# A change to a kernel

A Trainium2 kernel in raw Bass. Each change is traced through the code before it is run; then its result is given, and at the end why.

## The inputs

From the reference program:

~~~python
kernel_name = 'mk_flamingo_gated_d2_seqx_r2_d05e49'
~~~

The reference program's inputs, by name, type and shape:

~~~text
x: float32 [2, 2048, 512]
ctx_1024: float32 [2, 77, 512]
mask_BxS2_bf0: bool [2, 77]
g_xattn: float32 [2]
g_ffn: float32 [2]
L0_xattn_W: float32 [512, 512]
L0_xattn_b: float32 [512]
L0_ffn_w_up: float32 [2048, 512]
L0_ffn_w_down: float32 [512, 2048]
L1_xattn_Wq: float32 [512, 512]
L1_xattn_bq: float32 [512]
L1_xattn_Wkv: float32 [512, 1024]
L1_xattn_bkv: float32 [1024]
L1_xattn_Wout: float32 [512, 512]
L1_xattn_bout: float32 [512]
L1_ffn_gate_w: float32 [2048, 512]
L1_ffn_up_w: float32 [2048, 512]
L1_ffn_down_w: float32 [512, 2048]
L1_ffn_s_in: float32 [1]
L1_ffn_s_in_down: float32 [1]
~~~

## The kernel

This version passes the check below. Parts that the changes do not touch are left out, as marked.

~~~python
import numpy as np
import concourse.bass as bass
from concourse import mybir
from contextlib import ExitStack
F32, F16, BF16, F8 = mybir.dt.float32, mybir.dt.float16, mybir.dt.bfloat16, mybir.dt.float8e4
U8, U16, U32 = mybir.dt.uint8, mybir.dt.uint16, mybir.dt.uint32
ALU = mybir.AluOpType
ACT = mybir.ActivationFunctionType
AX = mybir.AxisListType
P = 128
B, S, D = 2, 2048, 512
M = 77
F = 2048
KD = D // P
KF = F // P
TILES = 4
T = TILES * P
GROUPS = B * S // T
HEADS, HD = 16, 32
HC = P // HD
NC = HEADS // HC
BLOCK = 16
PIECES = F * D // (P * F)
LN_EPS, RMS_EPS = 1e-5, 1e-8
FP4_MAX, FP8_MAX = 6.0, 448.0
SHRINK = 2.0 ** -14
ROUND8 = 1.5 * 2.0 ** 20
FP4_PIECES = [(n, i) for n in range(3) for i in range(PIECES)]
QUANT_PARTS = 5
START1 = (0, 1, 6, 7)
STATS1_AT = {2: (2,), 3: (3,)}
NORM1_AT = 5
LATE_QUANT, LATE_DOWN, LATE_OUT = 2, (4, 5, 6, 7), 8
VAR2_AT = START1[-1] + 7
NORM2_AT = VAR2_AT + 2
T2_AT = NORM2_AT + 1
UPS_A = 8
UP_AT = {T2_AT + 2 + i: i for i in range(UPS_A)}
LAG_MX, LAG_S = 1, 5
LAG_V = LAG_S + 2
LAG_ON, LAG_OT, LAG_OTL, LAG_OUT, LAG_X3 = (LAG_V + i for i in (1, 2, 3, 4, 5))
VAR4_AT = NC + NC - 1 + LAG_X3 + 1
X4_STEPS = {VAR4_AT + 1: (0, 1), VAR4_AT + 2: (2,), VAR4_AT + 3: (3,), VAR4_AT + 4: (4,)}
STEPS = TILES * NC + LAG_X3
HE = HD + 1
PAIR_ROWS = (slice(0, P // 2), slice(P // 2, P))
OA = HEADS // 2
MXR = 80
CHUNKS = F // D
UP_SLOTS = TILES * CHUNKS
TILE_AT = (1, 6, 11, 16)
TANH_UNITS = 4
GU_AT = {TILE_AT[t] + n: 4 * t + n for t in range(TILES) for n in range(4)}
QUANT_SLOTS = [TILE_AT[t] + 4 for t in range(TILES - 1)]
UPS_AT = {0: (8,), 1: (9,), 2: (10,), 3: (11,), 5: (12, 13, 14, 15)}
FILL_AT = {
# ... lines 57 to 62 left out
SLOT_MS, SLOT_RS = {5: 0, 10: 1}, {6: 0, 10: 1}
# ... lines 64 to 66 left out
SLOT_Q = TILE_AT[-1] + 4
# ... lines 68 to 70 left out
LAST_QUANT_AT = {SLOT_Q: 0, SLOT_Q + 1: 1, SLOT_Q + 3: 2, SLOT_Q + 4: 3}
DOWN4_FIRST, DOWN4_LAST = {QUANT_SLOTS[1]: 0}, {QUANT_SLOTS[2]: 1, SLOT_Q: 2}
OUT4_AT = {TILE_AT[3] + 2: 1, SLOT_Q + NC: 2}
SLOTS = SLOT_Q + NC + 1
TAIL_PARTS = ((0, 1), (2,), (3,), (4,))
PREP_SLOTS = SLOT_STATS1
PREPS = [(m, q) for m in range(len(FP4_PIECES)) for q in range(2, QUANT_PARTS)]
PREP_AT = {s: PREPS[len(PREPS) * s // PREP_SLOTS:len(PREPS) * (s + 1) // PREP_SLOTS] for s in range(PREP_SLOTS)}
POOL_MS = {UPS_A + 5: 0, UP_SLOTS: 1}
HT_AFTER = {3: 0, 4: 1, 6: 2, 8: 3}
WT_AT = [16 * (TILES * min(m, 2 * PIECES) + max(m - 2 * PIECES, 0)) for m in range(len(FP4_PIECES) + 1)]
WT_DONE = WT_AT[-1]
RADD = bass.bass_isa.ReduceOp.add
RMAX = bass.bass_isa.ReduceOp.max
def build(nc, x, ctx_t, ctx_n, mask, gates, s_in_r, w0, w0_t, b0_c, w_up_t, w_dn_t, wq, bq_c, wkv, bk_c, mask_t,
          bv_r, wout, bout_r, gate_w, up_w, down_w, out):
    with ExitStack() as ctx:
        def sb(name, shape, dt):
            return ctx.enter_context(nc.sbuf_tensor(name, shape, dt))
# ... lines 90 to 112 left out
        def cols(name, n):
            return sb(name, [P, n], F32)
        gate_in, tg = cols("gate_in", 4), cols("tg", 4)
        s_in = cols("s_in", 2)
# ... lines 117 to 127 left out
        region = sb("region", [P, 2 * KF * T], F16)
        half = KF * T
        def f16_at(at, *dims):
            return region[:, at:at + dims[0] * dims[1]].rearrange("p (a b) -> p a b", a=dims[0])
        hn = [f16_at(i * 2 * F, 2, F) for i in range(2)]
        ht = [f16_at(half + i * 2 * F, 2, F).rearrange("p a (f t) -> p a f t", f=KF) for i in range(2)]
        stage_w = region[:, :].bitcast(F32)
        stage_dn = [w[:, :, :].rearrange("p k f -> p (k f)").bitcast(F32) for w in (w_gate, w_gup)]
        def f32_at(at, n):
            return region[:, at:at + 2 * n].bitcast(F32)
        qt = sb("qt", [P, 2 * NC, T], F16)
        p32 = f32_at(F, 2 * HC * P).rearrange("p (r n) -> p r n", r=2)
# ... lines 140 to 157 left out
        ve2, sdev = sb("ve2", [P, 2, TILES], F32), sb("sdev", [P, 2, TILES], F32)
        nm3 = sb("nm3", [P, 2, MXR], F32)
        rr3 = cols("rr3", HEADS)
        hid = sb("hid", [P, F], F32)
# ... lines 162 to 167 left out
        NB = F // BLOCK
# ... lines 169 to 173 left out
        NW = PIECES * NB
# ... lines 175 to 187 left out
        bank = [ctx.enter_context(nc.psum_tensor(f"bank{i}", [P, D], F32)) for i in range(8)]
        names = ("pool_step pool_const dve_step loaded_small loaded_w0 loaded_w0t loaded_b0 loaded_kv loaded_q "
                 "loaded_o loaded_up loaded_dn loaded_piece0 loaded_piece1 split wout_hi wout_lo ctx_psum ctx_done keys_hi keys_both tern_part tern_done wsum_all "
                 "wmax_part wmax_all piece_read piece_codes wt_done last_turn0 last_turn1 tanh_done").split()
        per = dict(xin=32, var1=2, var2=1, var3=1, var4=2, rstd1=2, rstd2=1, rstd3=1, rstd4=2,
                   xn1=4, xn2=4, xn3=4, tr1=4, tr2=4, tr3=4, xh1=4, xh2=4, xh3=4, xl1=4, xl2=4, xl3=4,
                   sc1=4, nm1=4, ex1=4, p1t=4, p1h=4, p1l=4, o1=4, x1=4,
                   up=16, g32=16, hh=16, hl=16, sq=16, ms=2, rms=2, ht_even=64, ht_odd=64, dn=4, x2=4,
                   qp=4, q32=4, qh=4, ql=8, sc3=16, nm3=16, nmc=4, nmt=4, mh=4, ml=4,
                   s3=16, p3=16, p3l=16, o3=16, on3=8, ott=4, oth=4, otl=4, out3=4, x3=4,
                   xq=2, xqt=32, gu=16, th=16, gate=16, hg=TANH_UNITS, hid=16, hq=4, hqt=64, dn4=4,
                   out4=4, stored=32)
        ahead = dict(stored=per["stored"])
        sm = {n: ctx.enter_context(nc.semaphore("p_" + n)) for n in names}
        sg = {n: ctx.enter_context(nc.semaphore("g_" + n)) for n in per}
        def tile_at(n, lag):
            t, c = divmod(n - lag, NC)
            return t if c == NC - 1 and 0 <= t < TILES else None
        def tile1_at(n, lag):
            return START1.index(n - lag) if n - lag in START1 else None
        def state_bank(stage, t):
            return bank[t % 2]
        o_parts = (bank[2][:, 0:OA * HE], bank[5][:, 0:OA * HE])
        def want_ht(eng, g, t):
            want(eng, ("ht_even", "ht_odd")[t % 2], g, 32 * (t // 2 + 1))
        def want(eng, name, g, k=None):
            eng.wait_ge(sg[name], g * per[name] + (per[name] if k is None else k) + ahead.get(name, 0))
        x_g_ap = x.rearrange("b (g t p) d -> g b p t d", t=TILES // B, p=P)
        out_g_ap = out.rearrange("b (g t p) d -> g b p t d", t=TILES // B, p=P)
        block = ctx.enter_context(nc.Block())
        @block.sync
        def _(sp):
            def load(dst, src, name):
                sp.dma_start(dst, src).then_inc(sm[name], 16)
            def load_x(g):
                for b in range(B):
                    sp.dma_start(xin[:, 2 * b:2 * b + 2, :], x_g_ap[g, b]).then_inc(sg["xin"], 16)
            def chunks(w, k):
                return w.rearrange("(k p) d -> p k d", k=k)
            def load_piece(dst, n, i, m):
                name = f"loaded_piece{m % 2}"
                w = (gate_w, up_w, down_w)[n]
                if n < 2:
                    load(dst.rearrange("p (c d) -> p c d", c=TILES),
                         w.rearrange("(c p) d -> p c d", p=P)[:, TILES * i:TILES * (i + 1), :], name)
                else:
                    load(dst, w[i * P:(i + 1) * P, :], name)
            load(ct.rearrange("p k (b m) -> p k b m", b=B), ctx_t.rearrange("(k p) b m -> p k b m", p=P), "loaded_w0t")
# ... lines 236 to 238 left out
            for dst, src in ((gate_in, gates), (s_in, s_in_r), (bq, bq_c), (bk, bk_c)):
                load(dst[:, :], src, "loaded_small")
            sp.sem_inc(sg["stored"], ahead["stored"])
            load(wkv_s, chunks(wkv, KD), "loaded_kv")
            load(x3[0:M, 0:2, :], ctx_n, "loaded_kv")
# ... lines 244 to 249 left out
            for i in range(2):
                load(stage_dn[i].rearrange("p (k d) -> p k d", k=KF // 2),
                     chunks(w_dn_t, KF)[:, i * KF // 2:(i + 1) * KF // 2, :], "loaded_dn")
            sp.wait_ge(sm["ctx_psum"], 3)
            load(stage_w.rearrange("p (k f) -> p k f", k=KD), chunks(w_up_t, KD), "loaded_up")
            load_x(0)
            sp.wait_ge(sm["split"], 1)
            for m, (n, i) in enumerate(FP4_PIECES):
                if m < 2:
                    sp.wait_ge(sm["ctx_done"], 2)
                else:
                    sp.wait_ge(sm["wmax_part"], m - 1)
                load_piece(piece_in[m % 2], n, i, m)
            def turn(m):
                n, i = FP4_PIECES[m]
                sp.wait_ge(sm["piece_codes"], m + 1)
                if n == 2:
                    sp.dma_start_transpose(w_down[:, :, i * P:(i + 1) * P], hq[:, :]).then_inc(sm["wt_done"], 16)
                else:
                    for t in range(TILES):
                        c = TILES * i + t
                        sp.dma_start_transpose((w_gate, w_gup)[n][:, :, c * P:(c + 1) * P],
                                               hq[:, t * D:(t + 1) * D]).then_inc(sm["wt_done"], 16)
            def turn_ht(g, t):
                done = ("ht_even", "ht_odd")[t % 2]
                for i, made in enumerate(("hh", "hl")):
                    want(sp, made, g, CHUNKS * (t + 1))
                    if t >= 2 and i == 0:
                        want(sp, "dn", g, t - 1)
                    sp.dma_start_transpose(ht[i][:, t % 2], hn[i][:, t % 2]).then_inc(sg[done], 16)
            for m, (n, i) in enumerate(FP4_PIECES):
                if m < 2:
                    sp.wait_ge(sm["wmax_part"], len(FP4_PIECES) - 1 + m)
                else:
                    sp.wait_ge(sm["piece_read"], m - 1)
                load_piece(piece_in[m % 2], n, i, m)
                if m >= 2:
                    turn(m - 2)
                if m in HT_AFTER:
                    turn_ht(0, HT_AFTER[m])
            for m in (-2, -1):
                turn(len(FP4_PIECES) + m)
            def turn_x(g, h):
                want(sp, "xq", g, h + 1)
                if h:
                    want(sp, "xqt", g, 16)
                sp.dma_start_transpose(xqt[:, 2 * h:2 * h + 2].rearrange("p t k c -> p (t k) c"),
                                       hq[:, 2 * h * D:2 * (h + 1) * D]).then_inc(sg["xqt"], 16)
            def turn_h(g, t):
                want(sp, "hq", g, t + 1)
                if t:
                    want(sp, "dn4", g, t)
                sp.dma_start_transpose(hqt[:, :, :], hq[:, :]).then_inc(sg["hqt"], 16)
            def turn_last(g, a):
                want(sp, "hq", g, TILES + a)
                want(sp, "gu", g)
                sp.dma_start_transpose(last_t[:, a * KF // 2:(a + 1) * KF // 2, :],
                                       hq[:, 2 * a * D:2 * (a + 1) * D]).then_inc(sm[f"last_turn{a}"], 16)
            def turns(g, g1):
                turn_x(g, 0)
                if g1 is not None:
                    turn_ht(g1, 0)
                    turn_ht(g1, 1)
                turn_x(g, 1)
                turn_h(g, 0)
                if g1 is not None:
                    turn_ht(g1, 2)
                    turn_ht(g1, 3)
                turn_h(g, 1)
                turn_h(g, 2)
                if g1 is not None:
                    turn_h(g, 3)
                else:
                    for a in range(2):
                        turn_last(g, a)
            for g in range(GROUPS):
                turns(g, g + 1 if g + 1 < GROUPS else None)
            want(sp, "stored", GROUPS - 1)
        @block.gpsimd
        def _(pool):
# ... lines 330 to 341 left out
            for i in (1, 0):
                if i == 0:
                    pool.wait_ge(sm["tern_part"], 3)
                eng.partition_all_reduce(red[:, i:i + 1], wsum[:, i:i + 1], P, RADD).then_inc(sm["wsum_all"], 1)
            def root(stage, g):
                want(pool, f"var{stage}", g)
                eng.tensor_tensor(rstd[:, 0, :], ve[:, 0, :], powers[:, 0, :], ALU.pow).then_inc(sg[f"rstd{stage}"], 1)
            def root1(g, a):
                want(pool, "var1", g, a + 1)
                ts = slice(2 * a, 2 * a + 2)
                eng.tensor_tensor(rstd[:, 0, ts], ve[:, 0, ts], powers[:, 0, ts], ALU.pow).then_inc(sg["rstd1"], 1)
            def root4(g, a):
                want(pool, "var4", g, a + 1)
                eng.tensor_tensor(rstd[:, 1, 2 * a:2 * a + 2], ve[:, 1, 2 * a:2 * a + 2], powers[:, 0, 0:2],
                                  ALU.pow).then_inc(sg["rstd4"], 1)
            def low3(g, m):
                want(pool, "p3", g, m + 1)
                eng.tensor_tensor(pt3[1][0:M, m % 2, :], p32[0:M, m % 2, :], pt3[0][0:M, m % 2, :],
                                  ALU.subtract).then_inc(sg["p3l"], 1)
            def low(g, s):
                t, n = divmod(s, CHUNKS)
                ns = slice(n * D, (n + 1) * D)
                want(pool, "hh", g, s + 1)
                if t >= 2 and n == 0:
                    want_ht(pool, g, t - 2)
                eng.tensor_tensor(hn[1][:, t % 2, ns], g32[:, s % 2, :], hn[0][:, t % 2, ns],
                                  ALU.subtract).then_inc(sg["hl"], 1)
            def phase_a(g3, g1):
                for n in range(STEPS):
                    if g1 is not None and n == max(STATS1_AT):
                        root1(g1, 1)
                    if g1 is not None and n == VAR2_AT:
                        want(pool, "var2", g1)
                        eng.tensor_tensor(sdev[:, :, :], ve2[:, :, :], powers[:, :, :], ALU.pow).then_inc(sg["rstd2"], 1)
                    if g3 is not None and 0 <= n - LAG_S < TILES * NC:
                        low3(g3, n - LAG_S)
                    if g3 is not None and n == VAR4_AT:
                        root4(g3, 0)
                    if g1 is not None and n in UP_AT:
                        low(g1, UP_AT[n])
            def phase_b(g, s4):
                if s4 is not None:
                    root4(s4, 1)
                for s in range(UPS_A, UP_SLOTS):
                    low(g, s)
                    if s + 1 in POOL_MS:
# ... lines 388 to 406 left out
        def _(act):
# ... lines 408 to 417 left out
            act.wait_ge(sm["loaded_up"], 16)
            act.wait_ge(sm["tern_part"], 2)
            eng.activation(dump, stage_w, ACT.Abs, accum_out=wsum[:, 0:1]).then_inc(sm["tern_part"], 1)
            def x_hi(stage, g, t):
                want(act, f"tr{stage}", g, t + 1)
                eng.activation(xt[0][:, :, t * P:(t + 1) * P],
                               state_bank(stage, t)[:, :].rearrange("p (k t) -> p k t", k=KD),
                               ACT.Copy).then_inc(sg[f"xh{stage}"], 1)
            def stage1(g, n):
                if (u := tile1_at(n, 1)) is not None:
                    x_hi(1, g, u)
                if (u := tile1_at(n, 3)) is not None:
                    want(act, "nm1", g, u + 1)
                    eng.activation(p1[:, u % 2, :], bank[u % 2][:, 0:M], ACT.Exp, bias=nm1[:, u:u + 1],
                                   accum_out=rs1[:, u:u + 1]).then_inc(sg["ex1"], 1)
                if (u := tile1_at(n, 4)) is not None:
                    want(act, "p1t", g, u + 1)
                    eng.activation(pt1[0][:, u % 2, :], bank[u % 2][0:M, P:2 * P], ACT.Copy).then_inc(sg["p1h"], 1)
                if n == T2_AT + 1:
                    for t in range(TILES):
                        x_hi(2, g, t)
            def up(g, s):
                t, n = divmod(s, CHUNKS)
                want(act, "up", g, s + 1)
                if s >= 2:
                    want(act, "hl", g, s - 1)
                elif g:
                    want(act, "ql", g - 1)
                eng.activation(g32[:, s % 2, :], bank[s % 2][:, :], ACT.Gelu).then_inc(sg["g32"], 1)
                if t >= 2 and n == 0:
                    want_ht(act, g, t - 2)
                eng.activation(hn[0][:, t % 2, n * D:(n + 1) * D], bank[s % 2][:, :], ACT.Gelu).then_inc(sg["hh"], 1)
                want(act, "g32", g, s + 1)
                eng.activation(sq[:, :], g32[:, s % 2, :], ACT.Square,
                               accum_out=ssq[:, t, n:n + 1]).then_inc(sg["sq"], 1)
            def tanh4(g, u):
                want(act, "gate", g, u + 1)
                if u >= 2:
                    want(act, "hid", g, u - 1)
                eng.activation(th[:, u % 2, :], bank[4][:, :], ACT.Tanh, scale=half_cg[:, :]).then_inc(sg["th"], 1)
            def silu4(g, u):
                want(act, "gate", g, u + 1)
                if u >= 2:
                    want(act, "hid", g, u - 1)
                eng.activation(th[:, u % 2, :], bank[4][:, :], ACT.Silu, scale=cg[:, :]).then_inc(sg["th"], 1)
            def query(g, c):
                want(act, "qp", g, c + 1)
                if c >= 2:
                    want(act, "ql", g, 2 * (c - 1))
                else:
                    want(act, "hl", g)
                eng.activation(q32[:, c % 2, :], bank[2 + c % 2][:, :], ACT.Identity,
# ... lines 470 to 475 left out
            def powers_of(g, m):
                b = m // NC // 2
                want(act, "s3", g, m + 1)
                if m >= 2:
                    want(act, "p3l", g, m - 1)
                eng.activation(p32[0:M, m % 2, :], bank[6 + m % 2][0:M, :], ACT.Exp, bias=mcol[:, b:b + 1])
                if m >= 2:
                    want(act, "o3", g, m - 1)
                eng.activation(pt3[0][0:M, m % 2, :], bank[6 + m % 2][0:M, :], ACT.Exp,
                               bias=mcol[:, b:b + 1]).then_inc(sg["p3"], 1)
            def attend(g, n):
                t = tile_at(n, LAG_MX)
                if t is not None:
                    want(act, "nmt", g, t + 1)
                    eng.activation(mx[0:MXR, t % 2, :], bank[5][0:MXR, 0:P],
                                   ACT.Copy).then_inc(sg["mh"], 1)
                if 0 <= n - LAG_S < TILES * NC:
                    powers_of(g, n - LAG_S)
                t = tile_at(n, LAG_OT)
                if t is not None:
                    want(act, "ott", g, t + 1)
                    if t:
                        want(act, "out3", g, t)
                    eng.activation(ot[0], bank[3][:, :].rearrange("p (k t) -> p k t", k=KD),
                                   ACT.Copy).then_inc(sg["oth"], 1)
            def load_x(g):
                want(act, "x2", g - 1)
                for b in range(B):
                    eng.dma_start(xin[:, 2 * b:2 * b + 2, :], x_g_ap[g, b]).then_inc(sg["xin"], 16)
            def store(g, b):
                want(act, "out4", g, 2 * b + 2)
                eng.dma_start(out_g_ap[g, b], x3[:, 2 * b:2 * b + 2, :]).then_inc(sg["stored"], 16)
            def phase_a(g3, g1):
                for n in range(STEPS):
                    if g1 is not None:
                        stage1(g1, n)
                    if g3 is not None:
                        attend(g3, n)
                    if g3 and n == STORE1_AT:
                        store(g3 - 1, 1)
                    if g1 is not None and n in UP_AT:
                        up(g1, UP_AT[n])
            def phase_b(g, s4):
                for s in range(SLOTS):
                    if s4 is not None and s in GU_AT:
                        (tanh4 if GU_AT[s] < TANH_UNITS else silu4)(s4, GU_AT[s])
                    for u in UPS_AT.get(s, ()):
                        up(g, u)
                    if s == SLOT_LOAD and g + 1 < GROUPS:
                        load_x(g + 1)
                    for t in T3_AT.get(s, ()):
                        x_hi(3, g, t)
                    if s == SLOT_STORE0 and s4 is not None:
                        store(s4, 0)
# ... lines 530 to 549 left out
        def _(dve):
            eng = nc.vector
            steps = [0]
            def done(ins):
                steps[0] += 1
                ins.then_inc(sm["dve_step"], 1)
            def settle():
                dve.wait_ge(sm["dve_step"], steps[0])
            def split(hi, lo, src):
                done(eng.tensor_copy(hi, src))
                settle()
                done(eng.tensor_tensor(lo, src, hi, ALU.subtract))
            for a in (row_one, crow, borow, keys1, mrow, row_one_b, sel, mx, nm3):
                done(eng.memset(a[:], 0.0))
            done(eng.memset(ones[:, :], 1.0))
# ... lines 565 to 645 left out
            dve.wait_ge(sm["wout_lo"], 1)
            def tile_stats(stage, g, src, t):
                done(eng.bn_stats(stats[:, 1 if stage == 4 else 0, t, :], src[:, t, :]))
            def norm_stats(stage, g, tiles=range(TILES)):
                s = 1 if stage == 4 else 0
                ts = slice(tiles[0], tiles[-1] + 1)
                settle()
                for t in tiles:
                    done(eng.bn_aggr(mv[:, s, t, :], stats[:, s, t, :]))
                settle()
                dst = ve2[:, 0, ts] if stage == 2 else ve[:, s, ts]
                if stage == 2:
                    done(eng.tensor_copy(ve2[:, 1, :], mv[:, 0, :, 1]))
                    settle()
                eng.tensor_scalar(dst, mv[:, s, ts, 1], LN_EPS, None, ALU.add).then_inc(sg[f"var{stage}"], 1)
            def norm(stage, g, src, tiles=range(TILES)):
                want(dve, f"rstd{stage}", g, 1 + tiles[0] // 2 if stage == 1 else None)
                scale = rstd[:, 0, :]
                if stage == 2:
                    scale = sdev[:, 0, :]
                    done(eng.tensor_tensor(rn[:, :], sdev[:, 1, :], scale, ALU.mult))
                    settle()
                    done(eng.tensor_scalar(rn[:, :], rn[:, :], RMS_EPS, None, ALU.add))
                    settle()
                    done(eng.reciprocal(rn[:, :], rn[:, :]))
                    settle()
                    done(eng.tensor_tensor(rn[:, :], rn[:, :], scale, ALU.mult))
                    settle()
                    scale = rn[:, :]
                for t in tiles:
                    eng.tensor_scalar(xn[:, t, :], src[:, t, :], mv[:, 0, t, 0:1], scale[:, t:t + 1],
                                      ALU.subtract, ALU.mult).then_inc(sg[f"xn{stage}"], 1)
            def x_lo(stage, g, t):
                want(dve, f"xh{stage}", g, t + 1)
                sl = slice(t * P, (t + 1) * P)
                eng.tensor_tensor(xt[1][:, :, sl], state_bank(stage, t)[:, :].rearrange("p (k t) -> p k t", k=KD),
                                  xt[0][:, :, sl], ALU.subtract).then_inc(sg[f"xl{stage}"], 1)
            def stats1(g):
                want(dve, "xin", g)
                for t in (0, 1):
                    tile_stats(1, g, xin, t)
                norm_stats(1, g, (0, 1))
            def stage1(g, n):
                if n in STATS1_AT:
                    for t in STATS1_AT[n]:
                        tile_stats(1, g, xin, t)
                    if STATS1_AT[n][-1] == TILES - 1:
                        norm_stats(1, g, (2, 3))
                if n == NORM1_AT:
                    norm(1, g, xin, (2, 3))
                if (u := tile1_at(n, 1)) is not None:
                    x_lo(1, g, u)
                if (u := tile1_at(n, 2)) is not None:
                    want(dve, "sc1", g, u + 1)
                    eng.tensor_reduce(nm1[:, u:u + 1], bank[u % 2][:, 0:M], AX.X, ALU.max,
                                      negate=True).then_inc(sg["nm1"], 1)
                if (u := tile1_at(n, 4)) is not None:
                    want(dve, "p1h", g, u + 1)
                    eng.tensor_tensor(pt1[1][:, u % 2, :], bank[u % 2][0:M, P:2 * P], pt1[0][:, u % 2, :],
                                      ALU.subtract).then_inc(sg["p1l"], 1)
                    done(eng.reciprocal(rr1[:, u:u + 1], rs1[:, u:u + 1]))
                if (u := tile1_at(n, 5)) is not None:
                    settle()
                    want(dve, "o1", g, u + 1)
                    eng.scalar_tensor_tensor(xin[:, u, :], bank[u % 2][:, :], rr1[:, u:u + 1],
                                             xin[:, u, :], ALU.mult, ALU.add).then_inc(sg["x1"], 1)
                if (u := tile1_at(n, 6)) is not None:
                    want(dve, "x1", g, u + 1)
                    tile_stats(2, g, xin, u)
                if n == VAR2_AT:
                    norm_stats(2, g)
                if n == NORM2_AT:
                    norm(2, g, xin)
                if n == T2_AT + 1:
                    for t in range(TILES):
                        x_lo(2, g, t)
            def mean_square(g, a):
                ts = slice(2 * a, 2 * a + 2)
                want(dve, "sq", g, UP_SLOTS // 2 * (a + 1))
                done(eng.tensor_reduce(ms[:, ts], ssq[:, ts, :], AX.X, ALU.add))
                settle()
                eng.tensor_scalar(ms[:, ts], ms[:, ts], 1.0 / F, None, ALU.mult).then_inc(sg["ms"], 1)
            def root_scale(g, a):
                ts = slice(2 * a, 2 * a + 2)
                want(dve, "rms", g, a + 1)
                done(eng.tensor_scalar(rr2[:, ts], rms[:, ts], RMS_EPS, None, ALU.add))
                settle()
                done(eng.reciprocal(rr2[:, ts], rr2[:, ts]))
                settle()
                done(eng.tensor_scalar(rr2[:, ts], rr2[:, ts], tg[:, 2:3], None, ALU.mult))
                settle()
            def down2(g, t):
                want(dve, "dn", g, t + 1)
                eng.scalar_tensor_tensor(xb[:, t, :], bank[2 + t % 2][:, :], rr2[:, t:t + 1], xin[:, t, :],
                                         ALU.mult, ALU.add).then_inc(sg["x2"], 1)
            def down2_stats(g, t):
                down2(g, t)
                want(dve, "x2", g, t + 1)
                tile_stats(3, g, xb, t)
# ... lines 745 to 764 left out
            def quantise(src, scale, gain, parts, last, piece=None, tiles=range(TILES)):
# ... lines 766 to 782 left out
                if 3 in parts:
# ... lines 784 to 786 left out
                    if piece is not None:
                        ins.then_inc(sm["piece_read"], 1)
                        dve.wait_ge(sm["piece_read"], piece + 1)
                    else:
                        done(ins)
                        settle()
# ... lines 793 to 800 left out
            def x4(g, a):
                want(dve, "rstd4", g, a + 1)
                for t in (2 * a, 2 * a + 1):
                    done(eng.tensor_scalar(xb[:, t, :], x3[:, t, :], mv[:, 1, t, 0:1], rstd[:, 1, t:t + 1],
                                           ALU.subtract, ALU.mult))
                settle()
            def quant_x4(g, a, parts):
                src = xb[:, 2 * a:2 * a + 2, :].rearrange("p t d -> p (t d)")
                quantise(src, x_sc[:, :], x_g[:, :], parts, sg["xq"], tiles=(2 * a, 2 * a + 1))
            def hidden(g, u, buf=hid):
                n = u % 4
                want(dve, "th", g, u + 1)
                eng.scalar_tensor_tensor(th[:, u % 2, :], th[:, u % 2, :], 1.0, bank[4][:, :], ALU.add,
                                         ALU.mult).then_inc(sg["hg"], 1)
                want(dve, "hg", g, u + 1)
                want(dve, "gu", g, u + 1)
                eng.tensor_tensor(buf[:, n * D:(n + 1) * D], th[:, u % 2, :], bank[5][:, :], ALU.mult).then_inc(sg["hid"], 1)
            def hidden_whole(g, u, buf=hid):
                n = u % 4
                want(dve, "th", g, u + 1)
                want(dve, "gu", g, u + 1)
                eng.tensor_tensor(buf[:, n * D:(n + 1) * D], th[:, u % 2, :], bank[5][:, :], ALU.mult).then_inc(sg["hid"], 1)
            def quant4(g, t, parts, buf=hid):
                want(dve, "hid", g, 4 * t + 4)
                if QUANT_PARTS - 1 in parts:
                    if t:
                        want(dve, "hqt", g, 16 * t)
                    else:
                        want(dve, "xqt", g)
                scale, gain = (h_sc, h_g) if 4 * t < TANH_UNITS else (hs_sc, hs_g)
                quantise(buf[:, :], scale[:, :], gain[:, :], parts, sg["hq"])
            def out4(g, t, b=7):
                want(dve, "dn4", g, t + 1)
                eng.scalar_tensor_tensor(x3[:, t, :], bank[b][:, :], kd[:, :], x3[:, t, :], ALU.mult,
                                         ALU.add).then_inc(sg["out4"], 1)
            def prepare(m, q):
                n, i = FP4_PIECES[m]
                if q == PREPS[0][1]:
                    if i == 0:
                        block_scales(kept_w[n], th[:, 0, :], th[:, 1, :], kept_w[n], scale_w[n],
                                     wsc[:, n:n + 1], wg[:, n:n + 1])
                    j = len(FP4_PIECES) + m
                    dve.wait_ge(sm[f"loaded_piece{m % 2}"], 16 * (j // 2 + 1))
                if q == QUANT_PARTS - 1 and m:
                    dve.wait_ge(sm["wt_done"], WT_AT[m])
                quantise(piece_in[m % 2], None, None, [q], sm["piece_codes"], m)
            def row_max(g, n):
                t, c = divmod(n, NC)
                want(dve, "sc3", g, n + 1)
                if t >= 2 and c == 0:
                    want(dve, "nmt", g, t - 1)
                eng.tensor_reduce(nm3[:, t % 2, HC * c:HC * (c + 1)], bank[4][:, 0:HC * M].rearrange("p (h m) -> p h m", h=HC),
                                  AX.X, ALU.max, negate=True).then_inc(sg["nm3"], 1)
            def attend(g, n):
                m = n - LAG_ON
                if m % 2 == 1 and 0 <= m < TILES * NC:
                    t, a = divmod(m // 2, 2)
                    hs = slice(OA * a, OA * (a + 1))
                    want(dve, "o3", g, m + 1)
                    if t and a == 0:
                        want(dve, "ott", g, t)
                    src = o_parts[a].rearrange("p (h e) -> p h e", e=HE)
                    done(eng.reciprocal(rr3[:, hs], src[:, :, HD]))
                    settle()
                    eng.tensor_tensor(on3.rearrange("p (h e) -> p h e", h=HEADS)[:, hs], src[:, :, 0:HD],
                                      rr3[:, hs].unsqueeze(2).to_broadcast([P, OA, HD]), ALU.mult).then_inc(sg["on3"], 1)
                if 2 <= n < TILES * NC:
                    row_max(g, n)
                t = tile_at(n, 0)
                if t is not None:
                    want(dve, "nm3", g, NC * (t + 1))
                    eng.tensor_copy(nm3[:, t % 2, HD:HD + HEADS], nm3[:, t % 2, 0:HEADS]).then_inc(sg["nmc"], 1)
                t = tile_at(n, LAG_MX)
                if t is not None:
                    want(dve, "mh", g, t + 1)
                    eng.tensor_tensor(mx[HD:HD + HEADS, t % 2, :], bank[5][HD:HD + HEADS, 0:P],
                                      mx[HD:HD + HEADS, t % 2, :], ALU.subtract).then_inc(sg["ml"], 1)
                t = tile_at(n, LAG_OTL)
                if t is not None:
                    want(dve, "oth", g, t + 1)
                    eng.tensor_tensor(ot[1], bank[3][:, :].rearrange("p (k t) -> p k t", k=KD), ot[0],
                                      ALU.subtract).then_inc(sg["otl"], 1)
                t = tile_at(n, LAG_X3)
                if t is not None:
                    want(dve, "out3", g, t + 1)
                    if t == 0:
                        want(dve, "stored", g - 1)
                    eng.scalar_tensor_tensor(x3[:, t, :], bank[3][:, :], tg[:, 1:2], xb[:, t, :],
                                             ALU.mult, ALU.add).then_inc(sg["x3"], 1)
                    want(dve, "x3", g, t + 1)
                    tile_stats(4, g, x3, t)
                if n == VAR4_AT:
                    norm_stats(4, g, (0, 1))
                if n == min(X4_STEPS):
                    x4(g, 0)
                if n in X4_STEPS:
                    quant_x4(g, 0, X4_STEPS[n])
            def phase_a(g3, g1):
                for n in range(STEPS):
                    if g3 is not None:
                        attend(g3, n)
                    if g3 and n == LATE_QUANT:
                        quant4(g3 - 1, TILES - 1, (4,))
                    if g3 and n == LATE_OUT:
                        out4(g3 - 1, TILES - 1, 3)
                    if g1 is not None:
                        stage1(g1, n)
            def phase_b(g, s4):
                if s4 is not None:
                    norm_stats(4, s4, (2, 3))
                for s in range(SLOTS):
                    if s in SLOT_DOWN2[:-1] and s4 is None:
                        down2_stats(g, SLOT_DOWN2.index(s))
                    if s == SLOT_DOWN2[-1]:
                        down2_stats(g, TILES - 1)
                        norm_stats(3, g)
                    if s == SLOT_NORM3:
                        norm(3, g, xb)
                    if s4 is not None and s in X4_AT:
                        if 0 in X4_AT[s]:
                            x4(s4, 1)
                        elif s in GU_AT:
                            hidden(s4, GU_AT[s])
                        quant_x4(s4, 1, X4_AT[s])
                    for t in T3_AT.get(s - 1, ()):
                        x_lo(3, g, t)
                    if s4 is not None and s in GU_AT and s not in X4_AT:
                        (hidden if GU_AT[s] < TANH_UNITS else hidden_whole)(s4, GU_AT[s])
                    if s == SLOT_STATS1 and g + 1 < GROUPS:
                        stats1(g + 1)
# ... lines 931 to 942 left out
                    if s4 is None:
                        if s in SLOT_MS:
                            mean_square(g, SLOT_MS[s])
                        for m, q in PREP_AT.get(s, []):
                            prepare(m, q)
                    if s4 is not None:
# ... lines 949 to 956 left out
                        if s in LAST_QUANT_AT:
                            quant4(s4, TILES - 1, (LAST_QUANT_AT[s],))
                        if s in QUANT_SLOTS:
                            if t == 1:
                                out4(s4, 0)
                            quant4(s4, t, (3, 4))
                        if s in OUT4_AT:
                            out4(s4, OUT4_AT[s])
                    if s in SLOT_RS:
                        root_scale(g, SLOT_RS[s])
            def block_maxima(m):
                n, i = FP4_PIECES[m]
                dve.wait_ge(sm[f"loaded_piece{m % 2}"], 16 * (m // 2 + 1))
                eng.tensor_reduce(kept[m], piece_in[m % 2].rearrange("p (b j) -> p b j", j=BLOCK),
                                  AX.X, ALU.max, apply_absolute_value=True).then_inc(sm["wmax_part"], 1)
            stats1(0)
            norm(1, 0, xin, (0, 1))
            for n in range(STEPS):
                stage1(0, n)
                if n % 2 == 0 and n // 2 < len(FP4_PIECES):
                    block_maxima(n // 2)
            dve.wait_ge(sm["wmax_part"], len(FP4_PIECES))
            for n in range(3):
                eng.tensor_reduce(wmax[:, n:n + 1], kept_w[n], AX.X, ALU.max).then_inc(sm["wmax_all"], 1)
            dve.wait_ge(sm["wsum_all"], 3)
            def scalar(out, a, b, op, c=None, op1=None):
                done(eng.tensor_scalar(out, a, b, c, op, op1) if op1 is not None else eng.tensor_scalar(out, a, b, None, op))
                settle()
            done(eng.reciprocal(wgl[:, :], red[:, 2:5]))
            settle()
            scalar(wgl[:, :], wgl[:, :], FP8_MAX * FP4_MAX, ALU.mult)
            scalar(wsc[:, :], wgl[:, :], 1 / FP4_MAX, ALU.mult)
            scalar(wg[:, :], wgl[:, :], SHRINK, ALU.mult)
            scalar(x_sc[:, :], s_in[:, 0:1], 1 / FP4_MAX, ALU.mult)
            scalar(x_g[:, :], s_in[:, 0:1], SHRINK, ALU.mult)
            scalar(inv[:, 0:2], wgl[:, 0:2], s_in[:, 0:1], ALU.mult)
            scalar(inv[:, 2:3], wgl[:, 2:3], s_in[:, 1:2], ALU.mult)
# ... lines 994 to 1016 left out
            def quant_tail(t, parts):
                want(dve, "hid", g, 4 * t + 4)
                if QUANT_PARTS - 1 in parts:
                    if t:
                        want(dve, "hqt", g, 16 * t)
                    else:
                        want(dve, "xqt", g)
                quantise(bufs[t % 2], hs_sc[:, :], hs_g[:, :], parts, sg["hq"])
            def quant_last(a, parts):
                want(dve, "hid", g, 4 * TILES - 2 + 2 * a)
                if QUANT_PARTS - 1 in parts:
                    want(dve, "hqt", g, 16 * (TILES - 1))
                quantise(bufs[1][:, 2 * a * D:2 * (a + 1) * D], hs_sc[:, :], hs_g[:, :], parts, sg["hq"],
                         tiles=(2 * a, 2 * a + 1))
            for t in range(TILES):
                for n in range(4):
                    hidden_whole(g, 4 * t + n, bufs[t % 2])
                    if t:
                        quant_tail(t - 1, TAIL_PARTS[n])
                    else:
                        quant_x4(g, 1, TAIL_PARTS[n])
                    if t > 1 and n == 2:
# ... lines 1039 to 1045 left out
        def _(pe):
            mm, tr = nc.tensor.matmul, nc.tensor.transpose
            def product(out, pairs):
                for n, (lhs, rhs) in enumerate(pairs):
                    last = mm(out, lhs, rhs, start=(n == 0), stop=(n == len(pairs) - 1))
                return last
            pe.wait_ge(sm["loaded_w0t"], 2 * 16)
            for c in range(KD):
# ... lines 1054 to 1057 left out
            pe.wait_ge(sm["loaded_w0"], 16)
            pe.wait_ge(sm["ctx_done"], 1)
            for c in range(KD):
                product(bank[2 + c // 2][:, 256 * (c % 2):256 * (c % 2) + B * M],
                        [(w0_s[:, k, c * P:(c + 1) * P], et[:, k, :]) for k in range(KD)])
            product(bank[6][0:2, 0:B * M],
                    [(b0_two[:, k, :], et[:, k, :]) for k in range(KD)]).then_inc(sm["ctx_psum"], 1)
            pe.wait_ge(sm["loaded_kv"], 6 * 16)
            for c in range(NC):
                product(bank[c // 2][:, 256 * (c % 2):256 * (c % 2) + B * M],
                        [(wkv_s[:, k, c * P:(c + 1) * P], ct[:, k, :]) for k in range(KD)])
            for b in range(B):
                last = product(bank[4 + b][0:M, :],
                               [(ct[:, k, b * M:(b + 1) * M], wkv_s[:, k, D:2 * D]) for k in range(KD)])
            last.then_inc(sm["ctx_psum"], 1)
            pe.wait_ge(sm["tern_done"], 3)
            def x_t(stage, g, t):
                want(pe, f"xn{stage}", g, t + 1)
                if t >= 2:
                    want(pe, *(("x1", g, t - 1) if stage == 1 else (f"xl{stage}", g, t - 1)))
                elif stage == 2:
                    want(pe, "x1", g, t + 3)
                elif stage == 3:
                    want(pe, "hh", g)
                for k in range(KD):
                    last = tr(state_bank(stage, t)[:, k * P:(k + 1) * P], xn[:, t, k * P:(k + 1) * P], ident[:, :])
                last.then_inc(sg[f"tr{stage}"], 1)
            def stage1(g, n):
                if (u := tile1_at(n, 2)) is not None:
                    b = u // 2
                    want(pe, "xl1", g, u + 1)
                    sl = slice(u * P, (u + 1) * P)
                    product(bank[u % 2][:, 0:M],
                            [pr for k in range(KD) for pr in ((xt[0][:, k, sl], keys0[0][:, k, b, :]),
                                                              (xt[0][:, k, sl], keys0[1][:, k, b, :]),
                                                              (xt[1][:, k, sl], keys0[0][:, k, b, :]))]
                            + [(row_one[:, :], crow[:, b, :])]).then_inc(sg["sc1"], 1)
                if (u := tile1_at(n, 3)) is not None:
                    want(pe, "ex1", g, u + 1)
                    tr(bank[u % 2][0:M, P:2 * P], p1[:, u % 2, :], ident[:, :]).then_inc(sg["p1t"], 1)
                if (u := tile1_at(n, 5)) is not None:
                    b = u // 2
                    want(pe, "p1l", g, u + 1)
                    product(bank[u % 2][:, :], [(pt1[0][:, u % 2, :], vals0[0][:, b, :]),
                                                (pt1[0][:, u % 2, :], vals0[1][:, b, :]),
                                                (pt1[1][:, u % 2, :], vals0[0][:, b, :])]).then_inc(sg["o1"], 1)
                if (u := tile1_at(n, 0)) is not None:
                    x_t(1, g, u)
                for t in {T2_AT: (0, 1), T2_AT + 1: (2, 3)}.get(n, ()):
                    x_t(2, g, t)
                if n in UP_AT:
                    up(g, UP_AT[n])
            def up(g, s, halves=(0, 1)):
                t, n = divmod(s, CHUNKS)
                if 0 not in halves:
                    pass
                elif s < 2:
                    want(pe, "xl2", g, s + 3)
                else:
                    want(pe, "hh", g, s - 1)
                    if n == 0 and t >= 2:
                        want(pe, "xl2", g, t + 1)
                ts = slice(t * P, (t + 1) * P)
                for h in halves:
                    for k in range(h * KD // 2, (h + 1) * KD // 2):
                        for i in range(2):
                            last = mm(bank[s % 2][:, :], xt[i][:, k, ts], w_up[:, k, n * D:(n + 1) * D],
                                      start=(k == 0 and i == 0), stop=(k == KD - 1 and i == 1))
                if 1 in halves:
                    last.then_inc(sg["up"], 1)
            def down(g, t, q, first, halves=(0, 1)):
                if q == 0 and 0 in halves:
                    want_ht(pe, g, t)
                    if t >= 2:
                        want(pe, "x2", g, t - 1)
                    elif not first:
                        want(pe, *(("on3", g - 1) if t == 0 else ("x3", g - 1)))
                for f in [4 * q + 2 * h + j for h in halves for j in range(2)]:
                    for i in range(2):
# ... lines 1137 to 1140 left out
            def gate_up(g, u):
                t, n = divmod(u, 4)
                ns = slice(n * D, (n + 1) * D)
                for i, (w, read) in enumerate(((w_gate, "hg"), (w_gup, "hid"))):
                    if u:
                        if read == "hg" and (g == GROUPS - 1 or u > TANH_UNITS):
                            want(pe, "th", g, u)
                        else:
                            want(pe, read, g, u)
                    if n == 0 and t % 2 == 0 and i == 0:
# ... lines 1151 to 1153 left out
                    last = product(bank[4 + i][:, :], [(xqt[:, t, k, :], w[:, k, ns]) for k in range(KD)])
                    last.then_inc(sg["gate" if i == 0 else "gu"], 1)
            def down4(g, t):
                want(pe, *(("out4", g, t) if t else ("p3", g)))
                want(pe, "hqt", g, 16 * (t + 1))
                product(bank[7][:, :], [(hqt[:, k, :], w_down[:, k, :]) for k in range(KF)]).then_inc(sg["dn4"], 1)
            def late_down(g, q):
                if q == 0:
                    want(pe, "qh", g + 1)
                    want(pe, "hqt", g)
                for k in range(4 * q, 4 * q + 4):
                    last = mm(bank[3][:, :], hqt[:, k, :], w_down[:, k, :], start=(k == 0), stop=(k == KF - 1))
                if q == 3:
                    last.then_inc(sg["dn4"], 1)
            def query(g, c):
                if c >= 2:
                    want(pe, "qh", g, c - 1)
                else:
                    want(pe, "x2", g, c + 3)
                cs = slice(c * P, (c + 1) * P)
                product(bank[2 + c % 2][:, :],
                        [pr for k in range(KD) for pr in ((w_q[0][:, k, cs], xt[0][:, k, :]),
                                                          (w_q[0][:, k, cs], xt[1][:, k, :]),
                                                          (w_q[1][:, k, cs], xt[0][:, k, :]))]).then_inc(sg["qp"], 1)
            def scores(g, n):
# ... lines 1179 to 1184 left out
                if n:
                    want(pe, "nm3", g, n)
                at, ms = bank[4], slice(b * M, (b + 1) * M)
                mm(at[:, 0:HC * M], row_one_b[:, :], mrow[:, b].rearrange("p h m -> p (h m)"), start=True, stop=False)
# ... lines 1189 to 1194 left out
            def turn_max(g, t):
                want(pe, "nmc", g, t + 1)
                if t >= 2:
                    want(pe, "on3", g, 2 * (t - 1))
                tr(bank[5][0:MXR, 0:P], nm3[:, t % 2, :], ident[:, :]).then_inc(sg["nmt"], 1)
            def shifted_scores(g, m):
                t, c = divmod(m, NC)
# ... lines 1202 to 1204 left out
                if m >= 2:
                    want(pe, "p3", g, m - 1)
                elif m == 1 and g:
                    want(pe, "out4", g - 1, TILES - 1)
                for j in range(HC):
# ... lines 1210 to 1230 left out
            def attend(g, n):
                t = tile_at(n, LAG_MX)
                if t is not None:
                    turn_max(g, t)
                if 2 <= n < TILES * NC:
                    scores(g, n)
                if 0 <= n - LAG_S < TILES * NC:
                    shifted_scores(g, n - LAG_S)
                if 0 <= n - LAG_V < TILES * NC:
                    weigh(g, n - LAG_V)
                t = tile_at(n, LAG_OT)
                if t is not None:
                    want(pe, "on3", g, 2 * t + 2)
                    if t:
                        want(pe, "x3", g, t)
                    elif g:
                        want(pe, "out4", g - 1)
                    for k in range(KD):
                        last = tr(bank[3][:, k * P:(k + 1) * P], on3[:, k * P:(k + 1) * P], ident[:, :])
                    last.then_inc(sg["ott"], 1)
                t = tile_at(n, LAG_OUT)
                if t is not None:
                    want(pe, "otl", g, t + 1)
                    product(bank[3][:, :],
                            [pr for k in range(KD) for pr in ((ot[0][:, k, :], w_o[0][:, k, :]),
                                                              (ot[0][:, k, :], w_o[1][:, k, :]),
                                                              (ot[1][:, k, :], w_o[0][:, k, :]))]
                            + [(row_one[:, :], borow[:, :])]).then_inc(sg["out3"], 1)
            def phase_a(g3, g1):
                for n in range(STEPS):
                    if g3 is not None:
                        attend(g3, n)
                    if g1 is not None:
                        stage1(g1, n)
                    if g3 and n in LATE_DOWN:
                        late_down(g3 - 1, LATE_DOWN.index(n))
# ... lines 1267 to 1310 left out
def kernel(x, ctx_1024, mask_BxS2_bf0, g_xattn, g_ffn, L0_xattn_W, L0_xattn_b, L0_ffn_w_up, L0_ffn_w_down,
# ... lines 1312 to 1315 left out
    def rows(a, n):
        return np.broadcast_to(a, (n,) + a.shape)
    def by_chunk(a):
        return a.reshape(KD, P).T
# ... lines 1320 to 1334 left out
    for name, a in arrays.items():
        a = np.ascontiguousarray(a)
        ins[f"in_{name}"] = a
        args[name] = nc.dram_tensor(f"in_{name}", a.shape, mybir.dt.from_np(a.dtype), kind="ExternalInput").ap()
    out = nc.dram_tensor("out_x", (B, S, D), F32, kind="ExternalOutput").ap()
# ... lines 1340 to 1342 left out
~~~

## The check

Each version is built for the chip and then run in the instruction-level simulator with its race detector on. The run must end, and the outputs must be finite and agree with the reference within bounds. A version can fail by a data race, a semaphore race, a deadlock, NaN or inf, wrong values, a read of memory that it has not written, or a refusal by the build. The simulator fills memory that was never written with NaN and refuses most reads of bytes that still belong to an earlier tile.

## Change 1, to the kernel above

~~~diff
--- before.py
+++ after.py
@@ -35,7 +35,7 @@
 NORM2_AT = VAR2_AT + 2
 T2_AT = NORM2_AT + 1
 UPS_A = 8
-UP_AT = {T2_AT + 2 + i: i for i in range(UPS_A)}
+UP_AT = {T2_AT + 1 + i: i for i in range(UPS_A)}
 LAG_MX, LAG_S = 1, 5
 LAG_V = LAG_S + 2
 LAG_ON, LAG_OT, LAG_OTL, LAG_OUT, LAG_X3 = (LAG_V + i for i in (1, 2, 3, 4, 5))
@@ -206,7 +206,7 @@
         def tile1_at(n, lag):
             return START1.index(n - lag) if n - lag in START1 else None
         def state_bank(stage, t):
-            return bank[t % 2]
+            return bank[4 if stage == 2 and t == 2 else t % 2]
         o_parts = (bank[2][:, 0:OA * HE], bank[5][:, 0:OA * HE])
         def want_ht(eng, g, t):
             want(eng, ("ht_even", "ht_odd")[t % 2], g, 32 * (t // 2 + 1))
@@ -272,6 +272,8 @@
                                                hq[:, t * D:(t + 1) * D]).then_inc(sm["wt_done"], 16)
             def turn_ht(g, t):
                 done = ("ht_even", "ht_odd")[t % 2]
+                if t == 1 and g:
+                    want(sp, "out3", g - 1)
                 for i, made in enumerate(("hh", "hl")):
                     want(sp, made, g, CHUNKS * (t + 1))
                     if t >= 2 and i == 0:
@@ -433,9 +435,8 @@
                 if (u := tile1_at(n, 4)) is not None:
                     want(act, "p1t", g, u + 1)
                     eng.activation(pt1[0][:, u % 2, :], bank[u % 2][0:M, P:2 * P], ACT.Copy).then_inc(sg["p1h"], 1)
-                if n == T2_AT + 1:
-                    for t in range(TILES):
-                        x_hi(2, g, t)
+                for t in {T2_AT + 1: range(TILES - 1), T2_AT + 2: (TILES - 1,)}.get(n, ()):
+                    x_hi(2, g, t)
             def up(g, s):
                 t, n = divmod(s, CHUNKS)
                 want(act, "up", g, s + 1)
@@ -716,9 +717,8 @@
                     norm_stats(2, g)
                 if n == NORM2_AT:
                     norm(2, g, xin)
-                if n == T2_AT + 1:
-                    for t in range(TILES):
-                        x_lo(2, g, t)
+                for t in {T2_AT + 1: (1, 2), T2_AT + 2: (TILES - 1,)}.get(n, ()):
+                    x_lo(2, g, t)
             def mean_square(g, a):
                 ts = slice(2 * a, 2 * a + 2)
                 want(dve, "sq", g, UP_SLOTS // 2 * (a + 1))
@@ -897,6 +897,8 @@
                     quant_x4(g, 0, X4_STEPS[n])
             def phase_a(g3, g1):
                 for n in range(STEPS):
+                    if g1 is not None and n == T2_AT + 1:
+                        x_lo(2, g1, 0)
                     if g3 is not None:
                         attend(g3, n)
                     if g3 and n == LATE_QUANT:
@@ -972,6 +974,8 @@
             stats1(0)
             norm(1, 0, xin, (0, 1))
             for n in range(STEPS):
+                if n == T2_AT + 1:
+                    x_lo(2, 0, 0)
                 stage1(0, n)
                 if n % 2 == 0 and n // 2 < len(FP4_PIECES):
                     block_maxima(n // 2)
@@ -1073,7 +1077,10 @@
             pe.wait_ge(sm["tern_done"], 3)
             def x_t(stage, g, t):
                 want(pe, f"xn{stage}", g, t + 1)
-                if t >= 2:
+                if t == 2 and stage == 2:
+                    if g:
+                        want(pe, "nm3", g - 1)
+                elif t >= 2:
                     want(pe, *(("x1", g, t - 1) if stage == 1 else (f"xl{stage}", g, t - 1)))
                 elif stage == 2:
                     want(pe, "x1", g, t + 3)
@@ -1103,16 +1110,19 @@
                                                 (pt1[1][:, u % 2, :], vals0[0][:, b, :])]).then_inc(sg["o1"], 1)
                 if (u := tile1_at(n, 0)) is not None:
                     x_t(1, g, u)
-                for t in {T2_AT: (0, 1), T2_AT + 1: (2, 3)}.get(n, ()):
-                    x_t(2, g, t)
+                if n == T2_AT:
+                    for t in range(TILES - 1):
+                        x_t(2, g, t)
                 if n in UP_AT:
                     up(g, UP_AT[n])
+                if n == T2_AT + 1:
+                    x_t(2, g, TILES - 1)
             def up(g, s, halves=(0, 1)):
                 t, n = divmod(s, CHUNKS)
                 if 0 not in halves:
                     pass
                 elif s < 2:
-                    want(pe, "xl2", g, s + 3)
+                    want(pe, "xl2", g, 3 * s + 1)
                 else:
                     want(pe, "hh", g, s - 1)
                     if n == 0 and t >= 2:
~~~

### Trace

1. Hunks in order.
- `UP_AT` starts at `T2_AT + 1`: up products 0..7 move from steps 19..26 to 18..25.
- `state_bank`: stage 2, tile 2 moves from bank 0 to bank 4.
- `turn_ht`: for t=1 and g>0, SP also waits for `out3` of g-1.
- ACT `stage1`: `x_hi(2)` for tiles 0..2 at step 18, tile 3 at step 19.
- DVE `stage1`: `x_lo(2)` for tiles 1, 2 at step 18, tile 3 at 19.
- DVE `phase_a` and the opening loop: `x_lo(2, ., 0)` at the head of step 18.
- PE `x_t`: stage 2, tile 2 waits for `nm3` of g-1 when g>0, instead of `xl2`.
- PE `stage1`: tiles 0..2 transposed at 17; at 18 comes up(0), then tile 3. up(0) waits `xl2` 1, up(1) waits `xl2` 4.

2. Constants: VAR2_AT=14, NORM2_AT=16, T2_AT=17, STEPS=28, VAR4_AT=20, X4_STEPS 21..24. Attention lags: scores at steps 2..15, powers(15) at 20, weigh(15) at 22, `ott` at 12/16/20/24, `otl` at 13/17/21/25, `out3` at 14/18/22/26, `x3` at 15/19/23/27.

3. Is bank 0 free for up(0)? It held tile 0 only, since tile 2 went to bank 4. `x_lo` of tile 0 waits `xh2` 1, so `xl2` 1 means that both readers are finished, and both halves of xt for tile 0 are written. `want(pe, "xl2", g, 3 * s + 1)` gives 1 for s=0. The next writer, up(2), waits `hh` 1. Closed.

4. Is bank 1 free for tile 3 and up(1)? Tile 3 takes the branch `(f"xl{stage}", g, t - 1)`, so it waits `xl2` 2. DVE increments in the order 0, 1, 2, 3, so 2 covers tile 1, the only earlier holder. up(1) at step 19 waits 4, covering tile 3's readers. up(4..7) read tile 1 of xt, covered by that same wait on the PE queue.

5. Is bank 4 free for tile 2? For g>0 its users in this phase are scores 2..15 and `row_max`. `want(pe, "nm3", g - 1)` needs all 16 reductions; DVE issues the last at step 15, so it can be met at PE step 17. `turn_max` uses bank 5. The wait matches the real reader.

6. For g=0 bank 4 held the context product `bank[4 + b][0:M, :]`. Its reader is partly in lines left out. The transpose waits `xn2` 3, written by DVE after its context section and after `x1`, which itself needs ACT's `xh1`. Both possible PSUM reader engines are past that work; the Trainium skill states that ScalarE and VectorE queues are strict FIFO. No open path appears.

7. Who next overwrites bank 4? Scores or `gate_up`, all in later PE program order than up(1), which waited `xl2` 4. The read of tile 2 by `x_lo` is complete by then. ACT, DVE and PE all obtain the bank through `state_bank`, so no reader looks in bank 0. The transpose itself has the same fp32 operand form as its neighbours, 512 columns in one bank.

8. Can steps 17..19 deadlock? PE 17 issues tiles 0..2 after `xn2`, from DVE 16. ACT 18 copies tiles 0..2. DVE 18 starts with `x_lo` 0, needing only `xh2` 1. PE 18 runs attend first, with `out3` 2 needing `otl` 2 from DVE 17, then up(0), then tile 3 on `xl2` 2. DVE's attend at 18 has no due wait (m=10 is even; no OTL or X3), so tiles 1 and 2 follow. ACT's up(0) follows up(0) on PE. ACT 19 takes tile 3, DVE 19 handles `x3` on the `out3` of PE 18, then `x_lo` 3, then PE's up(1) runs. No cycle. For g=0 the same order holds without attention; the opening loop has the added call too.

9. Pool at 18..25: low3 of the step is issued before low of the step. ACT up(2) at 20 needs `hl` 1 from pool 18; up(3) needs 2 from pool 19; up(4) at 22 needs 3 from pool 20. Pool 20 first runs `root4`, waiting for DVE's `var4` at 20, which follows `x3` at 15 and 19. DVE reaches 20 without needing pool's low(2). `x4` at 21 needs that `rstd4`. No cycle.

10. The region aliases become the main question: can an earlier up write bytes still in use? `p32 = f32_at(F, 2 * HC * P)` covers f16 columns 2048..4095, exactly `hn[0][:, 1]`. up(4), now at 22, writes 2048..2559. low3(15) reads p32 at pool 20. up(4) waits `hl` 3, signalled by low(2) at pool 20, issued after low3(15) there. The Trainium skill (GPSIMD) says that each core takes the next instruction after finishing its share, and completion needs all eight cores, so `hl` 3 covers low3(15). ACT's own p32 writes are covered by the same wait: low3(15) waited `p3` 16 before them. Closed, with exactly zero steps of slack.

11. Other aliases lie in declarations left out. If `pt3` shares `hn[1][:, 1]`, low(4) needs `hh` 5, hence up(4), behind weigh(15) in PE step 22: ordered. If on3 shared the columns of s=6, up(6) at 24 still follows the `ott` transposes of PE 24.

12. What of ht? `turn_ht(g1, 0)` sits behind `turn_x(g, 0)` on SP, which waits `xq` 1, made by DVE at 24, after DVE 23 waited `o3` 16. Its effective gate hardly moves. `turn_ht(g1, 1)` was formerly ordered by up(7) at step 26, behind the output product. up(7) at 25 loses that order, and the new `want(sp, "out3", g - 1)` restores it: count 4 of the group, at PE step 26. SP is called with g1=g+1, so g-1 is the running attention group. Nothing in PE 25..26 needs SP's next transpose, so no hang. For group 0, no attention runs and the guard skips the wait.

13. Phase B: up(8) waits `xl2` 3, long met; ACT up(12) waits `ht_odd`, produced after `out3`, itself in phase A. The counts per group (`xl2`, `tr2`, `xh2` 4 each, `up` 16) are unchanged.

14. Weighing: no printed fault. The riskiest new access is tile 2's transpose into bank 4, closed by `want(pe, "nm3", g - 1)` before it and up(1)'s `xl2` 4 after it; next is hn over p32, closed by `hl` 3. The unseen aliases leave some doubt. The forecast is a pass.

Verdict before the run: it passes the check (chance of passing: 83 in 100).

### Result

The version passed the check. It also gave the right result on a Trainium2 chip.

## Why change 1 passed

A near version failed with a data race:

~~~text
RaceCondition: Single-core race (core 0)
WRITE(region) without proper synchronization with prior op READ(region) which is PE instruction #1169, but this WRITE is only synchronized with PE instructions through #1167. The current op is SDMA packets on HWDGE queue of SP (qSPDynamicHW) engines 0,1,2,3,4,5,6,7,8,9,10,11,12,13,14,15 (#93 on engine 0).
Prior Instruction I-9784 :  PE Matmult out=[dt.float32@bank3_set:[[512, 128], [1, 512]]] in=[dt.float16@w_o1_set:[[2048, 128], [1, 512]], dt.float16@region_set+15360:[[16384, 128], [1, 128]]] start_tensor_calc=False stop_tensor_calc=False tile_size=(128, 128) tile_position=(0, 0) 
[cut]
~~~

From that version to this one:

~~~diff
--- before.py
+++ after.py
@@ -273,4 +273,6 @@
             def turn_ht(g, t):
                 done = ("ht_even", "ht_odd")[t % 2]
+                if t == 1 and g:
+                    want(sp, "out3", g - 1)
                 for i, made in enumerate(("hh", "hl")):
                     want(sp, made, g, CHUNKS * (t + 1))
~~~

The easiest break is the second transposed tile. `ht[1][:, 1]` spans region columns 14336 to 16383. The message has the PE reading `w_o1` with region offset 15360, which matches `(ot[0][:, k, :], w_o[1][:, k, :])`, so `ot[0]` lies under that slot.

For t=1, `want(sp, made, g, CHUNKS * (t + 1))` waits only for count 8, up(7)'s products. In the kernel before the change, up(7) ran at step 26, after that step's output product on the PE queue, so count 8 implied that `ot` had been read. The change moves up(7) to step 25, ahead of the last output product.

The near version lacks only `want(sp, "out3", g - 1)`. Its SP write was ordered with the PE through #1167, likely up(7)'s last matmul, and raced with #1169, which fits the second matmul of the step-26 product. The writer's tile is not named; likely it is t=1's `hl` transpose. The added wait requires all four `out3` counts of the running attention group. The rule, from the code and the message, is that a semaphore covers only work ordered before its increment. A simulator pass settles nothing about the chip, but the reported chip run was right; no chip run of the near version is shown.

The trace in hindsight. The forecast was right. Step 12 decided it: up(7) at step 25 loses its order behind the output product of step 26, and the `out3` wait restores it. The step did not show which bytes are shared; the message places `ot[0]` at 15360 in region, under `ht[1][:, 1]`. Step 14 ranked bank 4 and `p32` as the riskiest accesses, while the near run shows this wait to be essential.

Step 10 is wrong on its slack. `low3(15)` reads `p32[0:M, 1, :]`, region columns 3072 to 4095, which up(4) does not write. Columns 2048 to 2559 lie in `p32[:, 0, :]`, last read by `low3(14)` at pool 19, one step before the `low(2)` that signals `hl` 3, so the slack is not zero; the order that the step claims still holds. In step 9, "first" holds only against `low(2)`, since `low3(15)` is issued before `root4`. Steps 6 and 7 rest partly on left-out bank 4 users, and step 11 on guessed aliases. The pass reports no race there under the checker, which settles those doubts for this run only.

To carry over. When a producer moves earlier in an engine's program, check each DMA that waits only on its count: if the destination aliases an operand that engine used to read before the producer and now reads after it, the DMA needs a wait that covers that read, such as one on that reader's own semaphore.
